# A change to a kernel

A Trainium2 kernel in Tile for eight cores. Each change is traced through the code before it is run; then its result is given, and at the end why.

## The inputs

From the reference program:

~~~python
kernel_name = 'mk_seq_postln_d1_jaxref_r2_bc0283'
_drawn_inputs = setup_float32
def setup_float32(seed: int=0):
    np.random.seed(seed)
    _w = jnp.asarray
    def _L0_attn_setup():
        import jax, jax.numpy as jnp
        import numpy as np
        import math
        HIDDEN = 512
        N_HEADS = 16
        HEAD = HIDDEN // N_HEADS
        key = jax.random.key(0)
        k1, k2, k3 = jax.random.split(key, 3)
        encodings = jax.random.normal(k1, (2, 1024, HIDDEN), dtype=jnp.float32)
        W_attn = jax.random.normal(k2, (HIDDEN, 3 * HIDDEN), dtype=jnp.float32) * 0.02
        b_attn = jnp.zeros((3 * HIDDEN,), dtype=jnp.float32)
        W_out = jax.random.normal(k3, (HIDDEN, HIDDEN), dtype=jnp.float32) * 0.02
        b_out = jnp.zeros((HIDDEN,), dtype=jnp.float32)
        return {'encodings': encodings, 'W_attn': W_attn, 'b_attn': b_attn, 'W_out': W_out, 'b_out': b_out}
    _L0_attn_in = _L0_attn_setup()
    def _L0_ffn_setup():
        import jax, jax.numpy as jnp
        import numpy as np
        CAPACITY_FACTOR = 0.5
        key = jax.random.key(0)
        ks = jax.random.split(key, 5)
        B, S, D, F = (4, 2048, 512, 2048)
        scale_in = 1.0 / np.sqrt(D)
        scale_ff = 1.0 / np.sqrt(F)
        return {'hidden_states': jax.random.normal(ks[0], (B, S, D), dtype=jnp.float32), 'w_router': jax.random.normal(ks[1], (D,), dtype=jnp.float32) * scale_in, 'W1': jax.random.normal(ks[2], (D, F), dtype=jnp.float32) * scale_in, 'b1': jnp.zeros((F,), dtype=jnp.float32), 'W2': jax.random.normal(ks[3], (F, D), dtype=jnp.float32) * scale_ff, 'b2': jnp.zeros((D,), dtype=jnp.float32)}
    _L0_ffn_in = _L0_ffn_setup()
    _d = {'L0_attn_encodings': _L0_attn_in['encodings'], 'L0_attn_W_attn': _L0_attn_in['W_attn'], 'L0_attn_b_attn': _L0_attn_in['b_attn'], 'L0_attn_W_out': _L0_attn_in['W_out'], 'L0_attn_b_out': _L0_attn_in['b_out'], 'L0_ffn_w_router': _L0_ffn_in['w_router'], 'L0_ffn_W1': _L0_ffn_in['W1'], 'L0_ffn_b1': _L0_ffn_in['b1'], 'L0_ffn_W2': _L0_ffn_in['W2'], 'L0_ffn_b2': _L0_ffn_in['b2']}
    _x0 = _d['L0_attn_encodings']
    _d['L0_attn_encodings'] = jax.random.normal(jax.random.fold_in(jax.random.key(0), 1), (8, 1024, 512), dtype=_x0.dtype)
    del _x0
    return _d
def setup_float32(seed=0):
    import zlib
    import numpy as np
    out = dict(_drawn_inputs(seed))
    spreads = {'L0_attn_b_attn': (0.0, 0.1),
     'L0_attn_b_out': (0.0, 0.1),
     'L0_ffn_b1': (0.0, 0.513),
     'L0_ffn_b2': (0.0, 0.358)}
    factors = {'L0_attn_W_attn': 2.955}
    for name, (base, spread) in spreads.items():
        noise = np.random.default_rng([zlib.crc32(name.encode()), seed]).standard_normal(out[name].shape)
        drawn = base * np.exp(spread * noise) if base else spread * noise
        out[name] = jnp.asarray(drawn.astype(out[name].dtype))
    for name, factor in factors.items():
        out[name] = (out[name] * factor).astype(out[name].dtype)
    return out
def setup_inputs():
    return {k: jnp.asarray(v).astype(jnp.bfloat16) for k, v in setup_float32(0).items()}
~~~

## The kernel

This version passes the check below. Parts that the changes do not touch are left out, as marked.

~~~python
import math
from collections import deque
from contextlib import ExitStack
from concourse import bass, mybir
from concourse.libnrt import CoreAddress, get_dma_mask_from_physical, logical_to_physical_core_id
BF = mybir.dt.bfloat16
F32 = mybir.dt.float32
F16 = mybir.dt.float16
I32 = mybir.dt.int32
U32 = mybir.dt.uint32
AF = mybir.ActivationFunctionType
ALU = mybir.AluOpType
AX = mybir.AxisListType
ENG = mybir.EngineType
P = 128
B, S, D, F = 8, 1024, 512, 2048
H, HD = 16, 32
KD = D // P
NT = S // P
CW = 256
NCH = S // CW
FT = F // P
KSEL = S // 2
NW = KSEL // P
NE = 6
SURE = KSEL - (NT - NE) * P
EPS = 1e-5
NEAR = 5
DENSE = 6
WIN = {1: [(0, 64), (64, 192), (192, 320), (320, 448)], 2: [(448, 576), (576, 704)],
       3: [(704, 832), (832, 960), (960, 1024)]}
XR = D + 2
def input_shard_spec():
    return {"L0_attn_encodings": (("core_a", "core_b", "hbm"), None, None)}
def route(arm):
    r = arm.logical % 8
    root = logical_to_physical_core_id(arm.logical - r, arm.node_id_4)
    to = CoreAddress.from_physical(root)
    return r, dict(pid=to.pnc, routing_id=to.rid,
                   dma_engine_mask=get_dma_mask_from_physical(arm.pa.phys, root))
def arrivals(arm, ranks):
    root = logical_to_physical_core_id(arm.logical, arm.node_id_4)
    return sum(get_dma_mask_from_physical(
        logical_to_physical_core_id(arm.logical + r, arm.node_id_4), root).bit_count() for r in ranks)
def kernel(tc, ins, outs):
# ... lines 46 to 54 left out
    fin = {w: nc.dram_tensor(f"fin{w}", [S, D], BF) for w in WIN}
    bas = nc.dram_tensor("bas", [S, D], BF)
    x1d = nc.dram_tensor("x1d", [S, D], BF)
    es = ExitStack()
    cst = es.enter_context(tc.sbuf_pool(name="cst", bufs=1))
    wrk = es.enter_context(tc.sbuf_pool(name="wrk", bufs=2))
    psS = es.enter_context(tc.psum_pool(name="psS", bufs=3))
    psA = es.enter_context(tc.psum_pool(name="psA", bufs=1))
    psF = es.enter_context(tc.psum_pool(name="psF", bufs=1))
    es_att = ExitStack()
    att = es_att.enter_context(tc.sbuf_pool(name="att", bufs=1))
    es_ep = ExitStack()
    ep = es_ep.enter_context(tc.sbuf_pool(name="ep", bufs=12))
    def sc(name, shape, dt):
        return cst.tile(shape, dt, name=name)
    def sa(name, shape, dt):
        return att.tile(shape, dt, name=name)
# ... lines 72 to 78 left out
    QK = sa("QK", [P, 2, KD, S], BF)
    V = sa("V", [P, NT, H, HD + 1], BF)
    xv = x[0].rearrange("(t p) d -> p t d", p=P)
    wav = wa[:, :].rearrange("(k p) n -> p k n", p=P)
    brow = sc("brow", [32, P], BF)
    warm = sc("warm", [P, 512], BF)
    nc.vector.memset(warm[:], 0.0)
    def load_wa(n0):
        nc.sync.dma_start(out=Wa[:, :, n0:n0 + CW], in_=wav[:, :, n0:n0 + CW])
# ... lines 88 to 119 left out
    bhl = sc("bhl", [P, 2, D], BF)
    ones = sc("ones", [P, P], BF)
    nc.vector.memset(ones[:], 1.0)
    nc.vector.memset(V[:, :, :, HD:HD + 1], 1.0)
    iof = wrk.tile([P, KSEL], F32, name="iof", tag="xr")
    nc.gpsimd.iota(iof[:], pattern=[[1, KSEL]], base=0, channel_multiplier=0,
                   allow_small_or_imprecise_dtypes=True)
    ioh = sc("ioh", [P, KSEL], F16)
    nc.vector.tensor_scalar(ioh[:], iof[:], -1024.0, None, ALU.add)
# ... lines 129 to 134 left out
    nc.gpsimd.iota(pidx[:, :, 0], pattern=[[1, NT]], base=0, channel_multiplier=0,
                   allow_small_or_imprecise_dtypes=True)
    nc.gpsimd.iota(pidx[:, :, 1], pattern=[[0, NT]], base=0, channel_multiplier=1,
                   allow_small_or_imprecise_dtypes=True)
    nc.vector.tensor_copy(pay[:, :, 0:2], pidx[:])
    nwsum = sc("nwsum", [P, 1], F32)
# ... lines 141 to 146 left out
    R = sc("R", [P, NT, H], F32)
    s_col = sc("s_col", [P, NT], F32)
    C = sc("C", [P, NT, CW], BF)
    cnt = sc("cnt", [P, NT], F32)
    rank = sc("rank", [P, NT], F32)
    PM = sc("PM", [P, NT, KSEL], BF)
# ... lines 153 to 157 left out
    for w in range(NW):
        info[w] = (sc(f"gate{w}", [P, 1], F32), sc(f"idx{w}", [P, 1], I32), sc(f"xs{w}", [P, D], BF),
                   sc(f"xsT{w}", [P, KD, P], BF))
    turn = [0, True]
    def bank(shape, dt, name):
        turn[0] ^= 1
        if turn[0] and turn[1]:
            return psA.tile(shape, dt, name=name, tag="a")
        return psF.tile(shape, dt, name=name, tag="f")
    def load_xT(t):
        pt = bank([P, 2, KD, P], BF, "ptx")
        for i in range(2):
            for d in range(KD):
                nc.tensor.transpose(pt[:, i, d, :], xn[:, t + i, d * P:(d + 1) * P], idb[:])
        for i in range(2):
            nc.vector.tensor_copy(xT[:, :, (t + i) * P:(t + i + 1) * P], pt[:, i, :, :])
    def qk_mm(ps, g, c0):
        for which in range(2):
            for d in range(KD):
                nc.tensor.matmul(ps[:, which * CW:(which + 1) * CW],
                                 Wa[:, d, which * D + g * P: which * D + (g + 1) * P],
                                 xT[:, d, c0:c0 + CW], start=(d == 0), stop=(d == KD - 1))
    def qk_out(ps, g, c0):
        nc.vector.tensor_tensor(QK[:, :, g, c0:c0 + CW], ps.rearrange("p (w c) -> p w c", w=2),
                                bT[:, g:g + 5:4].unsqueeze(2).to_broadcast([P, 2, CW]), ALU.add)
    def qk(g, j):
        ps = bank([P, 512], F32, "psqm")
        qk_mm(ps[:], g, j * CW)
        qk_out(ps[:], g, j * CW)
    def v_mm(ps, t):
        for d in range(KD):
            nc.tensor.matmul(ps, xT[:, d, t * P:(t + 1) * P], Wa[:, d, 2 * D:3 * D],
                             start=(d == 0), stop=(d == KD - 1))
    def vproj(t):
        ps = bank([P, 512], F32, "psv")
        v_mm(ps[:], t)
        nc.vector.tensor_copy(V[:, t, :, 0:HD], ps[:].rearrange("p (h e) -> p h e", h=H))
    scale = 1.0 / math.sqrt(HD)
    E = {}
    def score_unit(j, g, u):
        c0 = j * CW
        diag = u == j
        st = [psS.tile([P, 2, 512], F32, name=f"ps{a}", tag="s") for a in range(2)]
        for kk in range(2):
# ... lines 202 to 204 left out
            for h in range(4):
                hs = slice(HD * h, HD * (h + 1))
                nc.tensor.matmul(st[h // 2][:, h % 2, kk * CW: kk * CW + w],
                                 QK[hs, 1, g, kt * P:(kt + 1) * P], QK[hs, 0, g, c0 + q0:c0 + CW],
                                 start=True, stop=True)
        n = 384 if diag else 512
        for a in range(2):
            e = ep.tile([P, 2, 512], BF, name="e", tag="e")
# ... lines 213 to 218 left out
    AV = {}
    def av_group(j, g, part=None):
# ... lines 221 to 226 left out
        for i, (u, kk, qi, h) in enumerate(todo):
# ... lines 228 to 230 left out
            nc.tensor.matmul(av[:, qi, h, :], E[j, g, u, h // 2][:, h % 2, off:off + P],
                             V[:, 2 * u + kk, 4 * g + h, :], start=(i == 0),
                             stop=(i == len(todo) - 1), skip_group_check=True)
        if part == 0:
            return
# ... lines 236 to 240 left out
    on, OT, rs, mv, sr = {}, {}, {}, {}, {}
    def o_transpose(j, g0=0, g1=KD):
        pt = bank([P, g1 - g0, 2, P], BF, "pto")
        for g in range(g0, g1):
            for qi in range(2):
                nc.tensor.transpose(pt[:, g - g0, qi, :], on[j][:, qi, g * P:(g + 1) * P], idb[:])
        nc.vector.tensor_copy(OT[j][:, g0:g1, :].rearrange("p g c -> p (g c)"),
                              pt[:].rearrange("p g q c -> p (g q c)"))
    xrs = {}
    def resid(j):
        for t in (2 * j, 2 * j + 1):
            xrs[t] = wrk.tile([P, D], F32, name="xr", tag="xr")
            nc.gpsimd.tensor_tensor(xrs[t][:], xn[:, t, :], bias[:], ALU.add)
    def out_proj(j, qi):
        if qi == 0:
            mv[j] = wrk.tile([P, 2, 2], F32, name="mv", tag="mv")
        t = 2 * j + qi
        ps = bank([P, 512], F32, "pso")
        xr = xrs[t]
        for g in range(KD):
            nc.tensor.matmul(ps[:], OT[j][:, g, qi * P:(qi + 1) * P], Wo[:, g, :],
                             start=(g == 0), stop=(g == KD - 1))
        r = wrk.tile([P, D], F32, name="r", tag="r", bufs=4)
        rs[j, qi] = r[:]
        nc.vector.tensor_tensor(r[:], ps[:], xr[:], ALU.add)
    def stats(j, qi):
        st = wrk.tile([P, 6], F32, name="st", tag="st")
        nc.vector.bn_stats(st[:], rs[j, qi])
        nc.vector.bn_aggr(mv[j][:, qi, :], st[:])
    def res_begin(ps, t):
        nc.tensor.matmul(ps, idb[:], xn[:, t, :], start=True, stop=False)
        for i in range(2):
            nc.tensor.matmul(ps, e0[:], bhl[:, i, :], start=False, stop=False)
    looks = []
    def res_end(j, qi, ps, other_bank=()):
        for g in range(KD):
            i = nc.tensor.matmul(ps, OT[j][:, g, qi * P:(qi + 1) * P], Wo[:, g, :],
                                 start=False, stop=(g == KD - 1))
            for o in other_bank:
                tc.declare_no_dep(i.ins, o.ins, reason="another bank")
        rs[j, qi] = ps
    def res_stats(j, *qis):
        if j not in mv:
            mv[j] = wrk.tile([P, 2, 2], F32, name="mv", tag="mv")
        for qi in qis:
            st = wrk.tile([P, 6], F32, name="st", tag="st")
            looks.append(nc.vector.bn_stats(st[:], rs[j, qi]))
            nc.vector.bn_aggr(mv[j][:, qi, :], st[:])
    def raw_mm(j, ps):
        for qi in range(2):
            t = 2 * j + qi
            for g in range(KD):
                nc.tensor.matmul(ps[:, qi, 0:3], OT[j][:, g, qi * P:(qi + 1) * P], wow3[:, g, :],
                                 start=(g == 0), stop=(g == KD - 1))
            for d in range(KD):
                nc.tensor.matmul(ps[:, qi, 3:4], xT[:, d, t * P:(t + 1) * P], bTb[:, 28 + d:29 + d],
                                 start=(d == 0), stop=(d == KD - 1))
    def raw_out(j, ps):
        if j not in sr:
            sr[j] = wrk.tile([P, 2], F32, name="sr", tag="sr")
        nc.vector.reduce_sum(sr[j][:], ps[:], axis=AX.X)
    def raw_scores(j):
        ps = bank([P, 2, 4], F32, "pss")
        raw_mm(j, ps)
        raw_out(j, ps)
    last = {}
    def last_rows():
        for qi in range(2):
            res_begin(last["r"][:, qi, :], NT - 2 + qi)
        for qi in range(2):
            res_end(NCH - 1, qi, last["r"][:, qi, :])
        raw_mm(NCH - 1, last["s"])
    def keep(t0, t1, src):
        for t in range(t0, t1):
            for w in WIN:
                a, b = max(t * P, WIN[w][0][0]) - t * P, min(t * P + P, WIN[w][-1][1]) - t * P
                if a < b:
                    nc.sync.dma_start(out=fin[w][t * P + a:t * P + b, :], in_=src[a:b, t - t0, :])
        for to in (bas[:, :], out[0]):
            own.append(nc.sync.dma_start(out=to[t0 * P:t1 * P, :].rearrange("(t p) d -> p t d", p=P),
                                         in_=src[:, 0:t1 - t0, :]))
    own = []
    x1r = x1d[:, :].rearrange("(t p) d -> p t d", p=P)
    rstd_, nb_ = {}, {}
    def norm_a(j):
        mean, var = mv[j][:, :, 0], mv[j][:, :, 1]
        t1 = wrk.tile([P, 2], F32, name="t1", tag="t1")
        rstd_[j] = wrk.tile([P, 2], F32, name="rstd", tag="rstd")
        nb_[j] = wrk.tile([P, 2], F32, name="nb", tag="nb")
        nc.vector.tensor_scalar(t1[:], var, EPS, None, ALU.add)
        nc.gpsimd.tensor_tensor(rstd_[j][:], t1[:], mhalf[:], ALU.pow)
        nc.vector.scalar_tensor_tensor(nb_[j][:], mean, nwsum[:], sr[j][:], ALU.mult, ALU.add)
    def norm_s(j):
        nc.vector.scalar_tensor_tensor(s_col[:, 2 * j:2 * j + 2], nb_[j][:], cb[:], rstd_[j][:], ALU.add, ALU.mult)
    def norm_b(j, act):
        mean, var, rstd = mv[j][:, :, 0], mv[j][:, :, 1], rstd_[j]
        a = wrk.tile([P, 2], F32, name="a", tag="a")
        t2 = wrk.tile([P, 2], F32, name="t2", tag="t2")
        nm = wrk.tile([P, 2], F32, name="nm", tag="nm")
        nb1 = wrk.tile([P, 2], F32, name="nb1", tag="nb1")
        nb2 = wrk.tile([P, 2], F32, name="nb2", tag="nb2")
        base = wrk.tile([P, 2, D], BF, name="base", tag="base")
# ... lines 343 to 368 left out
    def compare(j):
        pr = bank([P, 2, P], F32, "psr")
        for qi in range(2):
            nc.tensor.transpose(pr[:, qi, :], s_col[:, 2 * j + qi:2 * j + qi + 1].to_broadcast([P, P]), idf[:])
        if j < NCH - 1:
            s2 = wrk.tile([P, 2, P], F32, name="s2", tag="s2")
            nc.vector.tensor_copy(s2[:], pr[:])
            pr = s2
        ahead[j] = pr
# ... lines 378 to 382 left out
        def both(u):
            nc.vector.tensor_scalar(C[:, u, :], prf, s_col[:, u:u + 1], None, ALU.is_le, ALU.add,
                                    accum_out=cnt[:, u:u + 1])
        def first():
            nc.vector.tensor_scalar(C[:, a, P:], pr[:, 1, :], s_col[:, a:a + 1], None, ALU.is_le, ALU.add,
                                    accum_out=cnt[:, a:a + 1])
        def own_tile(i, u):
            dd = C[:, u, i * P:(i + 1) * P]
            nc.vector.scalar_tensor_tensor(dd, pr[:, i, :], s_col[:, u:u + 1], tri[:], ALU.is_le, ALU.mult)
            nc.vector.scalar_tensor_tensor(dd, pr[:, i, :], s_col[:, u:u + 1], dd, ALU.is_lt, ALU.max)
# ... lines 393 to 395 left out
    def ranks(j):
        a, b = 2 * j, 2 * j + 1
        rp = bank([P, 2], F32, "rp")
        for i in range(2):
            us = [a + k for k in range(i + 1)] + list(range(a))
            for n, u in enumerate(us):
                nc.tensor.matmul(rp[:, i:i + 1], C[:, u, i * P:(i + 1) * P], ones[:, 0:1],
                                 start=(n == 0), stop=(n == len(us) - 1))
        if a:
# ... lines 405 to 408 left out
    def setup_a():
        pb = bank([P, 512], F32, "psb")
        for g in range(KD):
            nc.tensor.matmul(pb[:], bTb[:, 8 + g:9 + g].to_broadcast([P, P]), Wo[:, g, :],
                             start=(g == 0), stop=(g == KD - 1))
        nc.vector.tensor_tensor(bias[:], pb[:], bob[:], ALU.add)
    def setup_b():
        nc.vector.tensor_copy(bhl[:, 0, :], bias[:])
        nc.vector.tensor_tensor(bhl[:, 1, :], bias[:], bhl[:, 0, :], ALU.subtract)
    junk = sc("junk", [P, D], BF)
    def setup_c():
        nc.vector.reduce_sum(nwsum[:], wrb[:], axis=AX.X)
        nc.vector.tensor_scalar(nwsum[:], nwsum[:], -1.0, None, ALU.mult)
        nc.vector.scalar_tensor_tensor(junk[:], bias[:], 1.0, wrb[:], ALU.mult, ALU.mult, accum_out=cb[:])
    def setup_w(g):
        nc.vector.scalar_tensor_tensor(junk[:], Wo[:, g, :], 1.0, wrb[:], ALU.mult, ALU.mult,
                                       accum_out=wow[:, g:g + 1])
    def setup_z():
        for i in range(3):
            nc.vector.tensor_copy(wow3[:, :, i], wow[:])
            if i < 2:
                nc.vector.tensor_tensor(wow[:], wow[:], wow3[:, :, i], ALU.subtract)
    def gates(t0, t1):
        nc.scalar.activation(gt[:, t0:t1], s_col[:, t0:t1], AF.Tanh, scale=0.5)
    def pays(t0, t1):
        g = gt[:, t0:t1]
        nc.vector.tensor_scalar(g, g, 0.25, 0.25, ALU.mult, ALU.add)
        nc.vector.tensor_copy(pay[:, t0:t1, 2], g)
        nc.vector.tensor_tensor(pay[:, t0:t1, 3], g, pay[:, t0:t1, 2], ALU.subtract)
    def places(sel, n):
        pp_ = bank([P, NT], F32, "pp_")
        nc.tensor.matmul(pp_[:, 0:n], tri[:], sel[:, 0:n], start=True, stop=False)
        for t in range(n - 1):
            nc.tensor.matmul(pp_[:, t + 1:n], ones[:], sel[:, t:t + 1].to_broadcast([P, n - 1 - t]),
                             start=False, stop=(t == n - 2))
        nc.vector.scalar_tensor_tensor(place[:, 0:n], sel[:, 0:n], -1024.0, pp_[:, 0:n], ALU.mult, ALU.add)
    def certain():
        nc.vector.tensor_scalar(selr[:, 0:NE], rank[:, 0:NE], float(SURE), None, ALU.is_lt)
        places(selr, NE)
        nc.vector.tensor_scalar(selc[:, 0:NE], place[:, 0:NE], P - 1024.0, None, ALU.is_lt)
    def others():
        nc.vector.scalar_tensor_tensor(selr[:], rank[:], float(KSEL), selc[:], ALU.is_lt, ALU.subtract)
        places(selr, NT)
    def onehot(w, t0, t1):
        a = max(w - 1, 0) * P
        nc.vector.tensor_tensor(PM[:, t0:t1, w * P:(w + 1) * P],
                                ioh[:, a:a + P].unsqueeze(1).to_broadcast([P, t1 - t0, P]),
                                place[:, t0:t1].unsqueeze(2).to_broadcast([P, t1 - t0, P]), ALU.is_equal)
    def fetch(w):
# ... lines 458 to 462 left out
        pl = wrk.tile([P, 4], F32, name="pl", tag="pl")
# ... lines 464 to 472 left out
    def gather_T(w, pts, mid=None):
        n = NT if w else NE
        for d in range(KD):
            pt = pts[d * len(pts) // KD]
            for t in range(n):
                if mid and d == 0 and t == n // 2:
                    mid()
                nc.tensor.matmul(pt[:, d % (KD // len(pts)), :], x1b[:, t, d * P:(d + 1) * P],
                                 PM[:, t, w * P:(w + 1) * P], start=(t == 0), stop=(t == n - 1))
        m = KD // len(pts)
        for k, pt in enumerate(pts):
            nc.vector.tensor_copy(info[w][3][:, k * m:(k + 1) * m, :], pt)
    def gather_half(k):
        pt = bank([P, 2, P], F32, "ptg")
        for d in range(2):
            for t in range(NE):
                nc.tensor.matmul(pt[:, d, :], x1b[:, t, (2 * k + d) * P:(2 * k + d + 1) * P], PM[:, t, 0:P],
                                 start=(t == 0), stop=(t == NE - 1))
        nc.vector.tensor_copy(info[0][3][:, 2 * k:2 * k + 2, :], pt[:])
    def rows_T(w):
        gate, idx, xs, xsT = info[w]
        pt = bank([P, KD, P], BF, "ptg")
        for d in range(KD):
            nc.tensor.transpose(pt[:, d, :], xs[:, d * P:(d + 1) * P], idb[:])
        nc.vector.tensor_copy(xsT[:], pt[:])
# ... lines 498 to 501 left out
    qoff = sc("qoff", [P, NT], F32)
    nc.gpsimd.iota(qoff[:], pattern=[[P, NT]], base=0, channel_multiplier=0, allow_small_or_imprecise_dtypes=True)
    def guard_a():
        cl = wrk.tile([P, NT * H], F32, name="cl", tag="cl", bufs=1)
        rf = R[:].rearrange("p t h -> p (t h)")
        nc.vector.tensor_scalar(cl[:], rf, 1e-25, 1e25, ALU.max, ALU.min)
        nc.vector.scalar_tensor_tensor(cl[:], rf, 1.0, cl[:], ALU.mult, ALU.is_equal, accum_out=okn[:])
    def guard_b():
        pf = bank([1, 1], F32, "pf")
        nc.tensor.matmul(pf[:], okn[:], ones[:, 0:1], start=True, stop=True)
        nc.vector.tensor_copy(flag[:], pf[:])
    def guard():
        v = nc.values_load(flag[:], min_val=0, max_val=P * NT * H)
        with tc.If(v < P * NT * H, preferred_fallthrough_block=False):
            with tc.sbuf_pool(name="fb", bufs=1) as fb:
                exact(fb)
    def early():
        return [lambda: (gates(0, NE), certain()), lambda: onehot(0, 0, NE),
                lambda: (pays(0, NE), gather_T(0, [bank([P, KD, P], F32, "ptg")[:]])), lambda: fetch(0)]
    def exact(fb):
        onf = fb.tile([P, NT, D], BF, name="onf")
        base = fb.tile([P, NT, D], BF, name="basef")
        kpos = fb.tile([P, S], F32, name="kpos")
        nc.gpsimd.iota(kpos[:], pattern=[[1, S]], base=0, channel_multiplier=-1,
                       allow_small_or_imprecise_dtypes=True)
        mk = fb.tile([P, S], F32, name="mkf")
        qm = fb.tile([P, 4, P], BF, name="qm")
        nc.vector.memset(qm[:], 0.0)
        sm = fb.tile([P, S], F32, name="sm")
        ng = fb.tile([P, S], F32, name="ng")
        em = fb.tile([P, S], BF, name="em")
        eT = fb.tile([P, NT, P], BF, name="eT")
        oT = fb.tile([P, KD, P], BF, name="oTf")
        c1 = fb.tile([P, 8], F32, name="c1")
        st = fb.tile([P, 6], F32, name="stf")
        with tc.For_i(0, NT, 1) as t:
            td = bass.ds(t, 1)
            with tc.For_i(0, KD, 1) as g:
# ... lines 540 to 542 left out
                with tc.For_i(0, 4, 1) as h:
                    ps = psS.tile([P, 2, 512], F32, name="psx", tag="s")
                    for k in range(2):
                        nc.tensor.matmul(ps[:, k, :], qm[:, bass.ds(h, 1), :],
                                         QK[:, 1, bass.ds(g, 1), k * 512:(k + 1) * 512], start=True, stop=True)
                    nc.vector.tensor_scalar(mk[:], kpos[:], qoff[:, td], None, ALU.is_le)
                    nc.vector.tensor_tensor(sm[:], ps[:].rearrange("p a c -> p (a c)"), mk[:], ALU.mult)
# ... lines 550 to 552 left out
                    nc.vector.tensor_scalar(c1[:, 0:1], c1[:, 0:1], -scale, None, ALU.mult)
                    nc.scalar.activation(em[:], sm[:], AF.Exp, bias=c1[:, 0:1], scale=scale)
                    pt = psF.tile([P, NT, P], BF, name="ptx2", tag="f")
                    for k in range(NT):
                        nc.tensor.transpose(pt[:, k, :], em[:, k * P:(k + 1) * P], idb[:])
                    nc.vector.tensor_copy(eT[:], pt[:])
                    av = psF.tile([P, HD + 1], F32, name="avx", tag="f")
                    for k in range(NT):
                        nc.tensor.matmul(av[:], eT[:, k, :], V[:, k, bass.ds(g * 4 + h, 1), :],
                                         start=(k == 0), stop=(k == NT - 1))
                    nc.vector.reciprocal(c1[:, 1:2], av[:, HD:HD + 1])
                    nc.vector.tensor_scalar(onf[:, td, bass.ds(g * P + h * HD, HD)], av[:, 0:HD],
                                            c1[:, 1:2], None, ALU.mult)
            pt = psF.tile([P, KD, P], BF, name="ptx3", tag="f")
            for g in range(KD):
                nc.tensor.transpose(pt[:, g, :], onf[:, td, g * P:(g + 1) * P], idb[:])
            nc.vector.tensor_copy(oT[:], pt[:])
            ps = psF.tile([P, D], F32, name="psx3", tag="f")
            for g in range(KD):
                nc.tensor.matmul(ps[:], oT[:, g, :], Wo[:, g, :], start=(g == 0), stop=(g == KD - 1))
            r = sm[:, 0:D]
            nc.vector.tensor_tensor(r, ps[:], bias[:], ALU.add)
            nc.vector.tensor_tensor(r, r, xn[:, td, :], ALU.add)
            nc.vector.bn_stats(st[:], r)
            nc.vector.bn_aggr(c1[:, 2:4], st[:])
            nc.vector.tensor_scalar(c1[:, 4:5], c1[:, 3:4], EPS, None, ALU.add)
            nc.gpsimd.tensor_tensor(c1[:, 4:5], c1[:, 4:5], mhalf[:, 0:1], ALU.pow)
            nc.vector.tensor_scalar(r, r, c1[:, 2:3], c1[:, 4:5], ALU.subtract, ALU.mult)
            nc.vector.scalar_tensor_tensor(ng[:, 0:D], r, 1.0, wrb[:], ALU.mult, ALU.mult, accum_out=s_col[:, td])
            nc.vector.tensor_copy(x1b[:, td, :], r)
            nc.vector.tensor_tensor(c1[:, 5:6], c1[:, 4:5], c1[:, 4:5], ALU.mult)
            nc.vector.tensor_scalar(c1[:, 5:6], c1[:, 5:6], c1[:, 3:4], EPS / 4, ALU.mult, ALU.add)
            nc.gpsimd.tensor_tensor(c1[:, 5:6], c1[:, 5:6], mhalf[:, 0:1], ALU.pow)
            nc.vector.tensor_scalar(base[:, td, :], r, c1[:, 5:6], None, ALU.mult)
        nc.sync.dma_start(out=x1r[:, 0:NE, :], in_=x1b[:, 0:NE, :])
        keep(0, NE, base)
        ps = psS.tile([P, NT, P], F32, name="psx4", tag="s")
        for t in range(NE):
            nc.tensor.transpose(ps[:, t, :], s_col[:, t:t + 1].to_broadcast([P, P]), idf[:])
        n = NE * P
        sr_, lt, eq = sm[:, 0:n], mk[:, 0:n], ng[:, 0:n]
        nc.vector.tensor_copy(sr_, ps[:].rearrange("p t c -> p (t c)")[:, 0:n])
        with tc.For_i(0, NE, 1) as u:
            ud = bass.ds(u, 1)
            nc.vector.tensor_scalar(lt, kpos[:, 0:n], qoff[:, ud], None, ALU.is_lt)
            nc.vector.scalar_tensor_tensor(eq, sr_, s_col[:, ud], lt, ALU.is_equal, ALU.mult, accum_out=c1[:, 6:7])
            nc.vector.tensor_scalar(eq, sr_, s_col[:, ud], None, ALU.is_gt, ALU.add, accum_out=c1[:, 7:8])
            nc.vector.tensor_tensor(rank[:, ud], c1[:, 6:7], c1[:, 7:8], ALU.add)
        for step in early():
            step()
        nc.vector.tensor_copy(on[NCH - 1][:], onf[:, NT - 2:NT, :])
        o_transpose(NCH - 1)
        last_rows()
        raw_mm(NCH - 1, last["s"])
        res_stats(NCH - 1, 0)
    units = [(j, g, u) for j in range(NCH) for g in range(KD) for u in [j] + list(range(j))]
    with es, tc.manual_schedule(engines={ENG.PE, ENG.DVE, ENG.Activation}):
        wp = psF.tile([P, 512], F32, name="wp", tag="f")
        for _ in range(92):
            nc.tensor.matmul(wp[:, 0:40], warm[:, 0:P], warm[:, 0:40], start=True, stop=True)
        load_xT(0)
        ps0 = bank([P, 512], F32, "psqm")
        qk_mm(ps0[:], 0, 0)
        pt = psS.tile([P, 32], BF, name="ptb", tag="s")
        nc.tensor.transpose(pt[:], brow[:], idb[0:32, 0:32])
        nc.vector.tensor_copy(bT[:], pt[:])
        nc.vector.tensor_copy(bTb[:], pt[:])
        qk_out(ps0[:], 0, 0)
        for j in range(NCH):
            on[j] = att.tile([P, 2, D], BF, name="on", tag="on", bufs=NCH)
            OT[j] = att.tile([P, KD, CW], BF, name="OT", tag="OT", bufs=NCH)
        L = NCH - 1
        F1 = {
            3: [lambda: qk(1, 1)], 4: [lambda: vproj(2)], 5: [lambda: qk(2, 1)], 6: [lambda: vproj(3)],
            7: [lambda: qk(3, 1)], 8: [lambda: load_xT(4)], 9: [lambda: qk(0, 2)], 10: [lambda: qk(1, 2)],
            11: [lambda: vproj(4)], 12: [lambda: vproj(5)], 13: [setup_a], 14: [lambda: qk(2, 2)], 15: [lambda: out_proj(0, 0)],
            16: [lambda: qk(3, 2)], 17: [lambda: raw_scores(0), lambda: out_proj(0, 1)], 18: [lambda: load_xT(6)],
            19: [lambda: out_proj(1, 0), lambda: vproj(6)], 20: [lambda: qk(0, 3)], 21: [lambda: compare(0)], 22: [lambda: out_proj(1, 1)],
            23: [lambda: raw_scores(1), lambda: vproj(7)], 24: [lambda: ranks(0)], 25: [lambda: qk(1, 3)],
            26: [lambda: compare(1), lambda: out_proj(2, 0)], 27: [lambda: out_proj(2, 1)],
            28: [lambda: raw_scores(2)], 29: [lambda: qk(2, 3)], 30: [lambda: ranks(1), lambda: compare(2)], 31: [lambda: qk(3, 3)],
            34: [lambda: onehot(0, 0, NE)], 35: [lambda: gather_half(0)],
            36: [lambda: o_transpose(L, 1, 2)], 37: [lambda: gather_half(1)],
            38: [lambda: fetch(0), lambda: o_transpose(L, 2, 3)],
        }
        F2 = {
            3: [lambda: av_group(0, 0), lambda: setup_w(0)], 4: [lambda: av_group(0, 1), lambda: setup_w(1)],
            5: [lambda: av_group(0, 2), lambda: setup_w(2)], 6: [lambda: av_group(0, 3), lambda: setup_w(3)],
            7: [lambda: av_group(1, 0)], 8: [setup_z], 11: [lambda: o_transpose(0)], 13: [lambda: resid(0)],
            14: [lambda: o_transpose(1)], 15: [lambda: stats(0, 0)], 16: [setup_c], 17: [lambda: stats(0, 1), lambda: norm_a(0)],
            18: [lambda: resid(1), lambda: norm_s(0), lambda: norm_b(0, False)], 19: [setup_b], 20: [lambda: stats(1, 0)], 21: [lambda: compare_b(0, 0, 2)],
            22: [lambda: compare_b(0, 2), lambda: stats(1, 1)], 23: [lambda: norm_a(1)],
            24: [lambda: resid(2), lambda: norm_s(1), lambda: norm_b(1, False)], 25: [lambda: o_transpose(2)], 26: [lambda: compare_b(1, 0, 2)],
            27: [lambda: stats(2, 0), lambda: compare_b(1, 2)], 28: [lambda: stats(2, 1), lambda: norm_a(2)],
            29: [lambda: norm_s(2), lambda: norm_b(2, False)], 30: [lambda: compare_b(2, 0, 4)], 31: [lambda: compare_b(2, 4)],
            32: [lambda: o_transpose(L, 0, 1)], 33: [lambda: ranks(2), lambda: gates(0, NE), certain], 34: [lambda: pays(0, NE)],
        }
        qk(1, 0)
        score_unit(*units[0])
        qk(2, 0)
        score_unit(*units[1])
        qk(3, 0)
        load_xT(2)
        score_unit(*units[2])
        qk(0, 1)
        score_unit(*units[3])
        vproj(0)
        vproj(1)
        for n in range(3, len(units)):
            j, g, u = units[n]
            if n + 1 < len(units):
                score_unit(*units[n + 1])
            if n + 1 == len(units):
                last["r"] = psS.tile([P, 2, 512], F32, name="pso3", tag="s")
                av_group(j, g, 0)
                res_begin(last["r"][:, 0, :], NT - 2)
            for step in F1.get(n, []):
                step()
            if n > 7 and u == j:
                av_group(*units[n - 1][:2])
            for step in F2.get(n, []):
                step()
        av_group(L, KD - 1, 1)
        res_begin(last["r"][:, 1, :], NT - 1)
        turn[1] = False
        last["s"] = psA.tile([P, 2, 4], F32, name="pss3", tag="a")
        o_transpose(L, 3, 4)
        guard_a()
        res_end(L, 0, last["r"][:, 0, :])
        guard_b()
        res_stats(L, 0)
        res_end(L, 1, last["r"][:, 1, :], looks)
        raw_mm(L, last["s"])
        es_ep.close()
        guard()
        es_att.close()
        ffn = es.enter_context(tc.sbuf_pool(name="ffn", bufs=2))
        hT = {0: ffn.tile([P, FT, P], BF, name="hT", tag="hT")}
        for to in (warm[0:1, 0:1], hT[0][0:1, 0, 0:1]):
            nc.scalar.activation(to, mhalf[0:1, 0:1], AF.Gelu_apprx_tanh)
        res_stats(L, 1)
        raw_out(L, last["s"])
        norm_a(L)
        norm_s(L)
        def up(w, q, mid=None):
            if q == 0 and w:
                hT[w] = ffn.tile([P, FT, P], BF, name="hT", tag="hT")
            xsT, hp = info[w][3], psS.tile([P, 2, 512], F32, name="hp", tag="s")[:, 0, :]
            for ff in range(4):
                f = q * 4 + ff
                if mid and ff == 3:
                    mid()
                for d in range(KD):
                    nc.tensor.matmul(hp[:, ff * P:(ff + 1) * P], W1[:, d, f * P:(f + 1) * P], xsT[:, d, :],
                                     start=(d == 0), stop=(d == KD - 1))
            for ff in range(4):
                f = q * 4 + ff
                nc.scalar.activation(hT[w][:, f, :], hp[:, ff * P:(ff + 1) * P], AF.Gelu_apprx_tanh,
                                     bias=bT[:, 12 + f:13 + f])
        yps, yx = {}, {}
        def down(w, q0, q1):
            if w not in yps:
                yps[w] = [psA.tile([P, 512], F32, name="yp", tag="a")]
            for f in range(int(q0 * 4), int(q1 * 4)):
                nc.tensor.matmul(yps[w][0][:], hT[w][:, f, :], W2[:, f, :], start=(f == 0), stop=(f == FT - 1))
        def down_halves(w):
            yps[w] = [psA.tile([P, D // 2], F32, name="yp", tag="a"), psF.tile([P, D // 2], F32, name="yph", tag="f")]
            for k, yp in enumerate(yps[w]):
                for f in range(FT):
                    nc.tensor.matmul(yp[:], hT[w][:, f, :], W2[:, f, k * D // 2:(k + 1) * D // 2],
                                     start=(f == 0), stop=(f == FT - 1))
        lnv = {}
        def finish(w):
            finish_a(w)
            finish_b(w)
        xbs = {}
        def finish_x(w):
            gate, idx, xs, xsT = info[w]
            xbs[w] = ffn.tile([P, D], F32, name="xb", tag="xb")
            nc.vector.scalar_tensor_tensor(xbs[w][:], b2b[:], gate[:], xs[:], ALU.mult, ALU.add)
        def finish_a(w):
            gate, idx, xs, xsT = info[w]
            yx[w] = ffn.tile([P, XR], BF, name="yb", tag="yb")
            nc.vector.tensor_copy(yx[w][:, D:D + 2].bitcast(I32), idx[:])
            if w not in xbs:
                finish_x(w)
            xb = xbs[w]
            u_ = ffn.tile([P, D], F32, name="u_", tag="u_")
            n = len(yps[w])
            st = ffn.tile([P, n, 6], F32, name="st2", tag=f"st{n}")
            mv2 = ffn.tile([P, 2], F32, name="mv2", tag="mv2")
            for k, yp in enumerate(yps[w]):
                c = slice(k * D // n, (k + 1) * D // n)
                nc.vector.scalar_tensor_tensor(u_[:, c], yp[:], gate[:], xb[:, c], ALU.mult, ALU.add)
                nc.vector.bn_stats(st[:, k, :], u_[:, c])
            nc.vector.bn_aggr(mv2[:], st[:])
            t1 = ffn.tile([P, 1], F32, name="t12", tag="t12")
            lnv[w] = u_, mv2, t1
            if w == NW - 1:
                nc.scalar.activation(t1[:], mv2[:, 1:2], AF.Sqrt, bias=epsq[:])
                nc.vector.reciprocal(t1[:], t1[:])
                return
            nc.vector.tensor_scalar(t1[:], mv2[:, 1:2], EPS / 4, None, ALU.add)
            nc.gpsimd.tensor_tensor(t1[:], t1[:], mhalf[:, 0:1], ALU.pow)
        def finish_b(w):
            gate, idx, xs, xsT = info[w]
            u_, mv2, t1 = lnv[w]
            yb = yx[w]
            nc.vector.tensor_scalar(yb[:, 0:D], u_[:], mv2[:, 0:1], t1[:], ALU.subtract, ALU.mult)
            if w == NW - 1:
                merge_b(yb)
            for arm in tc.SwitchCoreId([ENG.Pool, ENG.SP], n=128):
                r, to = route(arm)
                if w == 1 and r in far:
                    cc.remote_dma(landF[:, r - NEAR], marks[:], remote_sem=sem["f"], **to)
                if r in near:
                    cc.remote_dma(landN[w][:, r - 1], yb[:], remote_sem=sem["n", w, r if w == NW - 1 else 0], **to)
                elif r in far:
                    if w == NW - 1:
                        if r not in dense:
                            cc.remote_dma(landN[w][:, r - 1], yb[:], remote_sem=sem["n", w, r], **to)
                            continue
                        for k, (a, b) in enumerate(WIN[w]):
                            cc.remote_dma(land[w][k][:, r - DENSE], merged[0:b - a, k, :], remote_sem=sem[w, k], **to)
                    for v in range(max(w, 1), NW if w < NW - 1 else 0):
                        nc.gpsimd.indirect_dma_start(
                            out=fin[v][:, :], out_offset=bass.IndirectOffsetOnAxis(ap=idx[:].bitcast(U32), axis=0),
                            in_=yb[:, 0:D], in_offset=None)
                        if v > w or w == 0:
                            continue
                        for k, (a, b) in enumerate(WIN[w]):
                            cc.remote_dma(land[w][k][:, r - NEAR], fin[w][a:b, :], remote_sem=sem[w, 0], **to)
                    if w > 1:
                        cc.remote_dma(landT[w][:, r - of(w)[0]], yb[:], remote_sem=sem["t"], **to)
                    if w == NW - 2:
                        for k, (a, b) in enumerate(WIN[NW - 1]):
                            if r in dense:
                                nc.sync.dma_start(out=stay[0:b - a, k, :], in_=fin[NW - 1][a:b, :])
                            else:
                                cc.remote_dma(landM[k][:, r - NEAR], fin[NW - 1][a:b, :], remote_sem=sem["m", 0], **to)
                else:
                    for v, ks in puts_of[w]:
                        if ks == [0]:
                            put(arm, 0, yb)
                        else:
                            near_put(arm, v, ks)
                    if w == 1:
                        cc.wait_inc(sem["f"], arrivals(arm, far), acquire=[landF[:]])
                    if w == NW - 1:
                        cc.wait_inc(sem["t"], sum(arrivals(arm, of(v)) for v in landT), acquire=[t[:] for t in landT.values()])
                    if w:
                        windows(arm, w, of(w), land[w], w)
                    if w == NW - 2:
                        windows(arm, NW - 1, range(NEAR, DENSE), landM, "m")
        def windows(arm, w, ranks, lands, key):
            if key != NW - 1:
                cc.wait_inc(sem[key, 0], len(lands) * arrivals(arm, ranks), acquire=[t[:] for t in lands])
            for k, (a, b) in enumerate(WIN[w]):
                if key == NW - 1:
                    cc.wait_inc(sem[key, k], arrivals(arm, ranks), acquire=[lands[k][:]])
                store(arm, ranks, out[ranks[0]:ranks[-1] + 1, a:b, :].rearrange("b p d -> p b d"), lands[k][:])
        def near_put(arm, w, ks):
            for k in ks:
                if w == NW - 1:
                    cc.wait_inc(sem["n", w, k], arrivals(arm, [k]), acquire=[landN[w][:, k - 1]])
                elif k == near[0]:
                    cc.wait_inc(sem["n", w, 0], arrivals(arm, near), acquire=[landN[w][:]])
                put(arm, k, landN[w][:, k - 1])
        NL = len(WIN[NW - 1])
        WL = [b - a for a, b in WIN[NW - 1]]
        LO = [sum(WL[:k]) for k in range(NL + 1)]
        hit = ffn.tile([P, LO[NL] + P], BF, name="hit", bufs=1)
        free = ffn.tile([P, NL], F32, name="free", bufs=1)
        diag = ffn.tile([P, NL, P], BF, name="diag", bufs=1)
        stay = ffn.tile([P, NL, D], BF, name="stay", bufs=1)
        merged = ffn.tile([P, NL, D], BF, name="merged", bufs=1)
        pm = []
        counts = []
        def merge_hits():
            nc.vector.tensor_scalar(hit[:, 0:LO[NL]], ioh[:, 0:LO[NL]], last_at[:], None, ALU.is_equal)
        def merge_free():
            pc = psF.tile([P, NL + 1], F32, name="pc", tag="f")
            counts.append(pc)
            for k in range(NL):
                nc.tensor.matmul(pc[:, k:k + 1], hit[:, LO[k]:LO[k] + P], ones[:, 0:1], start=True, stop=True)
            nc.vector.tensor_scalar(free[:], pc[:, 0:NL], -1.0, 1.0, ALU.mult, ALU.add)
            for k in range(NL):
                nc.vector.tensor_scalar(diag[:, k, :], idb[:], free[:, k:k + 1], None, ALU.mult)
        def merge_a():
            wp = psS.tile([P, 2, 512], F32, name="wp", tag="s")
            for _ in range(6):
                nc.tensor.matmul(wp[:, 1, :], warm[:, 0:P], warm[:], start=True, stop=True)
            for k, n in enumerate(WL):
                pm.append(psS.tile([P, 2, 512], F32, name="pm", tag="s"))
                for h in range(2):
                    nc.tensor.matmul(pm[k][0:n, h, 0:D // 2], diag[0:n, k, 0:n], stay[0:n, k, h * D // 2:(h + 1) * D // 2],
                                     start=True, stop=False)
        def merge_b(yb):
            for k, n in enumerate(WL):
                for h in range(2):
                    nc.tensor.matmul(pm[k][0:n, h, 0:D // 2], hit[:, LO[k]:LO[k + 1]], yb[:, h * D // 2:(h + 1) * D // 2],
                                     start=False, stop=True)
                nc.vector.tensor_copy(merged[0:n, k, 0:D // 2], pm[k][0:n, 0, 0:D // 2])
                nc.scalar.activation(merged[0:n, k, D // 2:D], pm[k][0:n, 1, 0:D // 2], AF.Copy)
        puts, stores = {}, {}
        near, far, dense = range(1, NEAR), range(NEAR, B), range(DENSE, B)
        def of(w):
            return dense if w == NW - 1 else far
        rows = deque((w, k) for w in range(NW) for k in (range(1, DENSE) if w == NW - 1 else near))
        puts_of = {}
        for w, early, after in ((0, 0, 0), (1, 4, 3), (2, 1, 4), (3, 0, DENSE - 1)):
            puts_of[w] = ([(v, [k]) for v, k in [rows.popleft() for _ in range(early)]] + [(w, [0])]
                          + [(v, [k]) for v, k in [rows.popleft() for _ in range(after)]])
        def store(arm, ranks, to, row):
            i = nc.sync.dma_start(out=to, in_=row)
            for o in puts.get(arm.logical, []):
                tc.declare_no_dep(i.ins, o.ins, reason="rows of other ranks")
            stores.setdefault(arm.logical, []).append((ranks, i))
        def put(arm, r, row):
            i = nc.gpsimd.indirect_dma_start(
                out=out[:, :, :].rearrange("b s d -> (b s) d"), element_offset=r * S * D,
                out_offset=bass.IndirectOffsetOnAxis(ap=row[:, D:D + 2].bitcast(U32), axis=0),
                in_=row[:, 0:D], in_offset=None)
            mine = puts.setdefault(arm.logical, [])
            for o in mine + (own if r else []) + [st for ranks, st in stores[arm.logical] if r not in ranks]:
                tc.declare_no_dep(i.ins, o.ins, reason="other rows")
            mine.append(i)
        def ship(ks):
            for arm in tc.SwitchCoreId([ENG.Pool, ENG.SP], n=128):
                r, to = route(arm)
                if r == 0 and ks[0] == 0:
                    cc.wait_entry_barrier(synchronizes=[landB[0][:]])
                for k in ks:
                    if r in near:
                        cc.remote_dma(landB[k][:, r - 1], bas[k * CW:(k + 1) * CW, :].rearrange("(t p) d -> p t d", p=P),
                                      remote_sem=sem["b", k], **to)
        def take(ks):
            for arm in tc.SwitchCoreId([ENG.Pool, ENG.SP], n=128):
                r, to = route(arm)
                for k in ks:
                    if r == 0:
                        cc.wait_inc(sem["b", k], arrivals(arm, near), acquire=[landB[k][:]])
                        for i in near:
                            store(arm, [i], out[i, k * CW:(k + 1) * CW, :].rearrange("(t p) d -> p t d", p=P),
                                  landB[k][:, i - 1])
        def mark():
            for k, w in enumerate(landT):
                nc.vector.tensor_scalar(marks[:, k, :], info[w][1][:].to_broadcast([P, 2]),
                                        float(WIN[w][0][0]), None, ALU.is_lt)
        def count_late():
            mk = ffn.tile([P, NW, B - NEAR], F32, name="mk", bufs=1)
            m1 = ffn.tile([P, 1], BF, name="m1", bufs=1)
            nc.vector.memset(mk[:], 0.0)
            for k, w in enumerate(landT):
                nc.vector.tensor_copy(mk[:, w, 0:len(of(w))], landF[:, of(w)[0] - NEAR:, k, 0])
            with nc.allow_low_precision("a count of at most 24"):
                nc.vector.reduce_sum(m1[:], mk[:].rearrange("p i b -> p (i b)"), axis=AX.X)
            return m1
        def sum_late(m1):
            pf = counts[0][0:1, NL:NL + 1]
            nc.tensor.matmul(pf, m1[:], ones[:, 0:1], start=True, stop=True)
            nc.vector.tensor_copy(late[:], pf)
        def late_rows():
            v = nc.values_load(late[:], min_val=0, max_val=P * (B - NEAR) * NW)
            with tc.If(v > 0, preferred_fallthrough_block=False):
                for i in landT:
                    for r in of(i):
                        row = landT[i][:, r - of(i)[0], :]
                        ix = ffn.tile([P, 1], I32, name="ix", tag="ix")
                        nc.vector.tensor_scalar(ix[:], row[:, D:D + 2].bitcast(I32), r * S, None, ALU.add)
                        nc.gpsimd.indirect_dma_start(
                            out=out[:, :, :].rearrange("b s d -> (b s) d"),
                            out_offset=bass.IndirectOffsetOnAxis(ap=ix[:].bitcast(U32), axis=0),
                            in_=row[:, 0:D], in_offset=None)
        landM = [ffn.tile([b - a, DENSE - NEAR, D], BF, name=f"landM{k}", bufs=1) for k, (a, b) in enumerate(WIN[NW - 1])]
        land = {w: [ffn.tile([b - a, len(of(w)), D], BF, name=f"land{w}{k}", bufs=1)
                    for k, (a, b) in enumerate(WIN[w])] for w in WIN}
        landT = {w: ffn.tile([P, len(of(w)), XR], BF, name=f"landT{w}", bufs=1) for w in range(2, NW)}
        landN = {w: ffn.tile([P, (DENSE if w == NW - 1 else NEAR) - 1, XR], BF, name=f"landN{w}", bufs=1)
                 for w in range(NW)}
        landB = [ffn.tile([P, NEAR - 1, 2, D], BF, name=f"landB{k}", bufs=1) for k in range(NCH)]
        late = ffn.tile([1, 1], I32, name="late", bufs=1)
        marks = ffn.tile([P, len(landT), 2], BF, name="marks", bufs=1)
        landF = ffn.tile([P, B - NEAR, len(landT), 2], BF, name="landF", bufs=1)
        nc.vector.memset(landF[:], 0.0)
        def blank():
            nc.vector.memset(stay[:], 0.0)
            nc.vector.memset(hit[:], 0.0)
        shared = [t[:] for w in land for t in land[w]] + [t[:] for t in [*landT.values(), *landN.values(), *landB, *landM, landF]]
        keys = ([(w, k) for w in WIN for k in range(len(WIN[w]) if w == NW - 1 else 1)] + ["t"] + [("b", k) for k in range(NCH)]
                + [("n", w, 0) for w in range(NW - 1)] + [("n", NW - 1, r) for r in range(1, DENSE)]
                + [("m", 0), "f"])
        with tc.collective(replica_groups=groups, shared_outs=shared, sems=len(keys)) as cc:
            sem = dict(zip(keys, cc.sems))
            up(0, 0)
            up(0, 1, lambda: compare(L))
            compare_b(L)
            down(0, 0, 0.25)
            up(0, 2)
            norm_b(L, True)
            up(0, 3)
            gates(NE, NT)
            down(0, 0.25, 1.75)
            ranks(L)
            down(0, 1.75, 2.25)
            others()
            down(0, 2.25, 3.25)
            ship([0, 3])
            take([0, 3, 1, 2])
            onehot(1, 0, 4)
            onehot(1, 4, NT)
            onehot(2, 0, NT)
            gather_T(1, [psF.tile([P, 2, P], F32, name="ptg", tag="f")[:],
                         psS.tile([P, 2, 512], F32, name="ptg1", tag="s")[:, 0, 0:2 * P].rearrange("p (d c) -> p d c", c=P)],
                     lambda: down(0, 3.25, 3.5))
            pays(NE, NT)
            finish_x(0)
            down(0, 3.5, 4)
            up(1, 0)
            fetch(1)
            onehot(3, 0, NT)
            up(1, 1)
            fetch(2)
            ship([1, 2])
            up(1, 2)
            finish_a(0)
            up(1, 3)
            finish_b(0)
            down(1, 0, 2)
            fetch(3)
            mark()
            down(1, 2, 3)
            rows_T(2)
            blank()
            down(1, 3, 4)
            up(2, 0)
            finish(1)
            for q in range(1, 4):
                up(2, q)
            rows_T(3)
            merge_hits()
            down(2, 0, 4)
            up(3, 0)
            finish(2)
            up(3, 1)
            merge_free()
            m1 = count_late()
            up(3, 2)
            sum_late(m1)
            up(3, 3)
            nc.scalar.activation(warm[0:1, 0:1], epsq[0:1, :], AF.Sqrt)
            down_halves(3)
            finish_a(3)
            merge_a()
            finish_b(3)
        late_rows()
~~~

## The check

Each version is built for the chip and then run in the instruction-level simulator with its race detector on. The run must end, and the outputs must be finite and agree with the reference within bounds. A version can fail by a data race, a semaphore race, a deadlock, NaN or inf, wrong values, a read of memory that it has not written, or a refusal by the build. The simulator fills memory that was never written with NaN and refuses most reads of bytes that still belong to an earlier tile. Tile gives a tile its slot at its first write; tiles of one tag take their slots in the order in which the code first writes them, while other ready work may be reordered; a deadlock over slots is found when the kernel is built.

## Change 1, to the kernel above

~~~diff
--- before.py
+++ after.py
@@ -750,6 +750,7 @@
             lnv[w] = u_, mv2, t1
             if w == NW - 1:
                 nc.scalar.activation(t1[:], mv2[:, 1:2], AF.Sqrt, bias=epsq[:])
+                nc.vector.tensor_copy(late[:], counts[0][0:1, 0, 0:1])
                 nc.vector.reciprocal(t1[:], t1[:])
                 return
             nc.vector.tensor_scalar(t1[:], mv2[:, 1:2], EPS / 4, None, ALU.add)
@@ -831,17 +832,15 @@
         def merge_hits():
             nc.vector.tensor_scalar(hit[:, 0:LO[NL]], ioh[:, 0:LO[NL]], last_at[:], None, ALU.is_equal)
         def merge_free():
-            pc = psF.tile([P, NL + 1], F32, name="pc", tag="f")
-            counts.append(pc)
+            pc = psF.tile([P, NL], F32, name="pc", tag="f")
             for k in range(NL):
                 nc.tensor.matmul(pc[:, k:k + 1], hit[:, LO[k]:LO[k] + P], ones[:, 0:1], start=True, stop=True)
-            nc.vector.tensor_scalar(free[:], pc[:, 0:NL], -1.0, 1.0, ALU.mult, ALU.add)
+            nc.vector.tensor_scalar(free[:], pc[:], -1.0, 1.0, ALU.mult, ALU.add)
             for k in range(NL):
                 nc.vector.tensor_scalar(diag[:, k, :], idb[:], free[:, k:k + 1], None, ALU.mult)
         def merge_a():
-            wp = psS.tile([P, 2, 512], F32, name="wp", tag="s")
             for _ in range(6):
-                nc.tensor.matmul(wp[:, 1, :], warm[:, 0:P], warm[:], start=True, stop=True)
+                nc.tensor.matmul(counts[0][:, 1, :], warm[:, 0:P], warm[:], start=True, stop=True)
             for k, n in enumerate(WL):
                 pm.append(psS.tile([P, 2, 512], F32, name="pm", tag="s"))
                 for h in range(2):
@@ -909,9 +908,8 @@
                 nc.vector.reduce_sum(m1[:], mk[:].rearrange("p i b -> p (i b)"), axis=AX.X)
             return m1
         def sum_late(m1):
-            pf = counts[0][0:1, NL:NL + 1]
-            nc.tensor.matmul(pf, m1[:], ones[:, 0:1], start=True, stop=True)
-            nc.vector.tensor_copy(late[:], pf)
+            counts.append(psS.tile([P, 2, 512], F32, name="wp", tag="s"))
+            nc.tensor.matmul(counts[0][0:1, 0, 0:1], m1[:], ones[:, 0:1], start=True, stop=True)
         def late_rows():
             v = nc.values_load(late[:], min_val=0, max_val=P * (B - NEAR) * NW)
             with tc.If(v > 0, preferred_fallthrough_block=False):
@@ -998,10 +996,10 @@
             merge_free()
             m1 = count_late()
             up(3, 2)
-            sum_late(m1)
             up(3, 3)
             nc.scalar.activation(warm[0:1, 0:1], epsq[0:1, :], AF.Sqrt)
             down_halves(3)
+            sum_late(m1)
             finish_a(3)
             merge_a()
             finish_b(3)
~~~

### Trace

1. The diff, hunk by hunk.
 - `finish_a`: for `w == NW - 1`, a vector copy `late[:] <- counts[0][0:1, 0, 0:1]` goes between the Sqrt activation and `reciprocal`.
 - `merge_free`: `pc` shrinks from `[P, NL + 1]` to `[P, NL]`, tag "f" of `psF`; it is no longer appended to `counts`.
 - `merge_a`: the local `wp` tile (tag "s" of `psS`) goes; the six warm matmuls write `counts[0][:, 1, :]`.
 - `sum_late`: allocates the `psS` tile `wp`, tag "s", `[P, 2, 512]` F32, appends it to `counts`, and writes `[0:1, 0, 0:1]`; its copy to `late` is gone.
 - Main sequence: `sum_late(m1)` moves from between `up(3, 2)` and `up(3, 3)` to after `down_halves(3)`, before `finish_a(3)`.

2. Names first. `counts = []` is defined beside `pm` before any call. `sum_late(m1)` appends, so `counts[0]` is the wp tile. Readers: `finish_a(3)`, called after `sum_late`, and `merge_a`, called after `finish_a(3)`. `finish_a(0..2)` return past the branch, since `w == NW - 1` holds only for 3. `finish_a` closes over `counts` and `late`; both are bound before its first call inside the collective block. No other use of `counts` is printed. The names resolve.

3. Shapes. NL = len(WIN[3]) = 3. `pc[:, k:k+1]` for k = 0, 1, 2 fits `[P, 3]`; `free` is `[P, 3]` and reads `pc[:]`, also `[P, 3]`. All columns of `pc` are written by matmuls before the read. The wp tile is 2 x 512 x 4 = 4096 bytes, two banks. `counts[0][0:1, 0, 0:1]` is in its first bank, `counts[0][:, 1, :]` fills its second, 512 fp32: one bank per matmul, as required. `late` is I32 `[1, 1]` and the source `[1, 1]` F32 in PSUM: the same dtype conversion as the removed copy. VectorE may read PSUM with one tensor input; legal.

4. PSUM space: `psS` bufs 3 x 2 banks = 6, `psA` 1, `psF` 1, total 8. No pool grows.

5. Slots of tag "s", three of them. The tail's order of first writes before: hp for `up(3,0)` to `up(3,3)`, then wp, pm0, pm1, pm2. After: the four hp tiles, then wp (first written by the `sum_late` matmul), pm0, pm1, pm2. The relative order is unchanged. Four tiles after the last hp want three slots: number them, with up(3,1)=A, up(3,2)=B, up(3,3)=C; then wp=A, pm0=B, pm1=C, pm2=A again. So pm2 needs wp released.

6. Does pm2 wait on something behind it? wp's accessors now: the `sum_late` matmul, the DVE copy in `finish_a(3)`, six warm matmuls in `merge_a`. All are traced before pm2's first matmul. The PE queue: sum_late, six warm, pm0 (2), pm1 (2), pm2 (2). The release needs the warm matmuls, ahead on PE, and the DVE copy. The DVE copy needs only the `sum_late` matmul and earlier DVE work. Does that earlier DVE work need anything later on PE? Between lie `finish_a(3)`'s scalar_tensor_tensor ops on `yps[3]`, whose producers `down_halves(3)` precede `sum_late` on PE; bn_stats, bn_aggr; then the copy. The Sqrt activation waits on `mv2`, on ScalarE, and the copy does not wait on it. No cycle. The pm tiles themselves are held until `merge_b`, but only three of them exist and nothing else uses tag "s" after.

7. Is the order in manual schedule relevant? The engines PE, DVE and Activation are under `tc.manual_schedule`, so each runs in code order. On DVE: bn_aggr, copy to `late`, reciprocal. On ScalarE: Sqrt, then later merge_b's activations. The reciprocal still follows Sqrt through the t1 dependency.

8. Could the warm matmuls and the DVE copy collide in PSUM? The copy reads partition 0 of the first bank; the warm matmuls write the second bank, 128 partitions. Different banks never collide; within one tensor, Tile tracks overlap by bank. If the tracker is conservative it merely adds a wait of PE on the copy, which again has no dependence on later PE work. The `sum_late` matmul into bank 0 precedes the copy by a true dependency.

9. Accumulation bits. `sum_late` uses `start=True, stop=True` in bank 0 and each warm matmul `start=True, stop=True` in bank 1. The Trainium skill's PSUM page states that a first-flag matmul clears bits only in the bank it writes, so neither disturbs the other. pm groups: h = 0 and 1 in separate banks, `start=True, stop=False`, closed in `merge_b`; nothing shares their banks between.

10. The previous slot of A: the hp of `up(3,1)` is read by Gelu activations on ScalarE; wp waits on those. They precede `down_halves(3)` anyway, which needs hT[3].

11. The psF tag "f", one slot. Writes: pc in `merge_free`, then `yph` in `down_halves(3)`. Previously pc was held until `sum_late`'s copy; now until the `free` tensor_scalar. Earlier release, in the same order: `yph` waits on DVE `free`, which precedes on DVE. What held the slot before pc is unchanged.

12. Lifetime of m1. It comes from `ffn` with `bufs=1`, written in `count_late` on DVE, read by the `sum_late` matmul later than before. Its tag "m1" has no second tile, so nothing overwrites it. `ones` is constant. m1 is fully written by reduce_sum over `mk`.

13. `late` read: `late_rows` does `nc.values_load(late[:], ...)` after the collective block. The writer is the copy in `finish_a(3)`, traced earlier; Tile orders the load behind it. `late` is written once on every core, since `finish_a(3)` is outside any SwitchCoreId arm. Same value: the sum of m1 over 128 partitions, exact in fp32.

14. Content of `landF` at count: `count_late` has not moved and still follows `finish(2)` and the `sem["f"]` wait issued in `finish_b(1)`. The semaphore waits of `finish_b` are untouched.

15. Does the moved matmul stall something? At its new place PE waits on m1, computed on DVE in `count_late` before `finish_a(3)`. Available. The warm matmuls use `warm[:, 0:P]`; `warm[0:1, 0:1]` is rewritten by the Sqrt activation before `down_halves`, whose result is finite; the warm results are never read.

16. Weighing. No fault emerged. The riskiest new access is the DVE read of `counts[0][0:1, 0, 0:1]` beside PE's warm writes into the same tile, and the reuse of that slot by pm2; it closes because the warm matmuls write `counts[0][:, 1, :]`, another bank, and the copy depends only on `sum_late`, which is ahead on PE. The forecast is a pass.

Verdict before the run: it passes the check (chance of passing: 90 in 100).

### Result

The version passed the check.

## Why change 1 passed

A near version deadlocked:

~~~text
concourse.bass_interp.DeadlockException: Deadlock detected!
Tile yph_6653 (needed by I-6670, InstMatmult from kernel.py::722) is waiting for a slot of tag 'f' of pool 'psF' (bufs=1); all of that tag's slots are held by pc_6595.
If the tiles on a line above must be live at the same time, raise bufs= for their tag or give some of them another tag.
Core 0, ins I-6671, InstMatmult from kernel.py::722 deadlocked waiting for instruction I-6670, InstMatmult from kernel.py::722 to start in instruction I-6671
Core 0, ins I-6672, InstMatmult from kernel.py::722 deadlocked waiting for instruction I-6671, InstMatmult from kernel.py::722 to start in instruction I-6672
[cut]
~~~

From that version to this one:

~~~diff
--- before.py
+++ after.py
@@ -751,4 +751,5 @@
             if w == NW - 1:
                 nc.scalar.activation(t1[:], mv2[:, 1:2], AF.Sqrt, bias=epsq[:])
+                nc.vector.tensor_copy(late[:], counts[0][0:1, 0, 0:1])
                 nc.vector.reciprocal(t1[:], t1[:])
                 return
@@ -761,5 +762,4 @@
             nc.vector.tensor_scalar(yb[:, 0:D], u_[:], mv2[:, 0:1], t1[:], ALU.subtract, ALU.mult)
             if w == NW - 1:
-                nc.vector.tensor_copy(late[:], counts[0][0:1, NL:NL + 1])
                 merge_b(yb)
             for arm in tc.SwitchCoreId([ENG.Pool, ENG.SP], n=128):
@@ -833,15 +833,13 @@
             nc.vector.tensor_scalar(hit[:, 0:LO[NL]], ioh[:, 0:LO[NL]], last_at[:], None, ALU.is_equal)
         def merge_free():
-            pc = psF.tile([P, NL + 1], F32, name="pc", tag="f")
-            counts.append(pc)
+            pc = psF.tile([P, NL], F32, name="pc", tag="f")
             for k in range(NL):
                 nc.tensor.matmul(pc[:, k:k + 1], hit[:, LO[k]:LO[k] + P], ones[:, 0:1], start=True, stop=True)
-            nc.vector.tensor_scalar(free[:], pc[:, 0:NL], -1.0, 1.0, ALU.mult, ALU.add)
+            nc.vector.tensor_scalar(free[:], pc[:], -1.0, 1.0, ALU.mult, ALU.add)
             for k in range(NL):
                 nc.vector.tensor_scalar(diag[:, k, :], idb[:], free[:, k:k + 1], None, ALU.mult)
         def merge_a():
-            wp = psS.tile([P, 2, 512], F32, name="wp", tag="s")
             for _ in range(6):
-                nc.tensor.matmul(wp[:, 1, :], warm[:, 0:P], warm[:], start=True, stop=True)
+                nc.tensor.matmul(counts[0][:, 1, :], warm[:, 0:P], warm[:], start=True, stop=True)
             for k, n in enumerate(WL):
                 pm.append(psS.tile([P, 2, 512], F32, name="pm", tag="s"))
@@ -911,5 +909,6 @@
             return m1
         def sum_late(m1):
-            nc.tensor.matmul(counts[0][0:1, NL:NL + 1], m1[:], ones[:, 0:1], start=True, stop=True)
+            counts.append(psS.tile([P, 2, 512], F32, name="wp", tag="s"))
+            nc.tensor.matmul(counts[0][0:1, 0, 0:1], m1[:], ones[:, 0:1], start=True, stop=True)
         def late_rows():
             v = nc.values_load(late[:], min_val=0, max_val=P * (B - NEAR) * NW)
~~~

The easiest place to break was the single slot of tag "f" in `psF`. `down_halves(3)` allocates `yph` there, and its first matmul needs `pc` gone. In this version `pc` is last read by `nc.vector.tensor_scalar(free[:], pc[:], -1.0, 1.0, ALU.mult, ALU.add)` in `merge_free`, which the code writes well before `down_halves(3)`, so the slot frees in time.

The near version kept the late count inside `pc` (column `NL`) and copied it to `late` in `finish_b`, just before `merge_b(yb)`. The count's matmul into `pc`, in `sum_late`, stood behind `down_halves(3)` on the tensor queue, since the order of the calls is the same in both versions. The copy is behind `finish_a(3)` on the vector queue, and `finish_a(3)` reads `yps[3]`, which includes `yph`. So `yph` waited for `pc`'s release, and the release waited for work that needs `yph`. The message says this: `yph_6653` waits for tag 'f', `bufs=1`, held by `pc_6595`.

What prevents it is `counts.append(psS.tile([P, 2, 512], F32, name="wp", tag="s"))`: the count lives in a tag "s" slot. That slot's last users, the copy in `finish_a` and the warm matmuls, stand before `pm`'s third tile, which takes it next. The rule comes from the message: all live tiles of a tag must fit its `bufs`.

The trace in hindsight. The forecast was right. Step 11 decided it: `pc` is now held only "until the `free` tensor_scalar", so `yph` can take the one "f" slot. Steps 5 and 6 close the other slot risk, `pm`'s third tile after wp.

False: step 14, "the `sem["f"]` wait issued in `finish_b(1)`". `cc.wait_inc(sem["f"], ...)` executes nothing there by default; it makes later accesses to `landF`, named in `acquire=`, wait, so `count_late`'s reads wait for the count.

The pass settles step 8's doubt about the tracker only as far as no deadlock and no race in the simulator; the chip is not run. Step 15's finite Sqrt result rests on `epsq`, which is set in left-out lines.

To carry over. When a PSUM result is moved or its reading copy is deferred, check for the tag's single slot that no last use of the old tile, write or read, stands, on its engine's queue, behind work that needs the next tile of that tag.
